# A change to a kernel

A Trainium2 kernel in raw Bass. Each change is traced through the code before it is run; then its result is given, and at the end why.

## The inputs

From the reference program:

~~~python
kernel_name = 'mk_metaformer_d4_conv_nhwc256_r2_9624d7'
~~~

The reference program's inputs, by name, type and shape:

~~~text
x: float32 [8, 32, 32, 128]
L0_conv_w1: float32 [128, 16]
L0_conv_b1: float32 [16]
L0_conv_w2: float32 [16, 128]
L0_conv_b2: float32 [128]
L0_conv_gamma: float32 [128]
L0_conv_beta: float32 [128]
L0_conv_moving_mean: float32 [128]
L0_conv_moving_var: float32 [128]
L0_ffn_gate_w: float32 [128, 8]
L0_ffn_gate_b: float32 [8]
L0_ffn_w1: float32 [8, 128, 512]
L0_ffn_b1: float32 [8, 512]
L0_ffn_w2: float32 [8, 512, 128]
L0_ffn_b2: float32 [8, 128]
L1_conv_W1: float32 [128, 32]
L1_conv_b1: float32 [32]
L1_conv_W2: float32 [32, 72]
L1_conv_b2: float32 [72]
L1_ffn_Wg: float32 [128, 8]
L1_ffn_bg: float32 [8]
L1_ffn_W1: float32 [8, 128, 512]
L1_ffn_b1: float32 [8, 512]
L1_ffn_W2: float32 [8, 512, 128]
L1_ffn_b2: float32 [8, 128]
L2_conv_base_weight: float32 [128, 128]
L2_conv_spline_weight: float32 [128, 128, 9]
L2_conv_spline_scaler: float32 [128, 128]
L2_conv_bn_base_gamma: float32 [128]
L2_conv_bn_base_beta: float32 [128]
L2_conv_bn_base_mean: float32 [128]
L2_conv_bn_base_var: float32 [128]
L2_conv_bn_spline_gamma: float32 [128]
L2_conv_bn_spline_beta: float32 [128]
L2_conv_bn_spline_mean: float32 [128]
L2_conv_bn_spline_var: float32 [128]
L2_ffn_gate_w: float32 [128, 8]
L2_ffn_gate_b: float32 [8]
L2_ffn_W1: float32 [8, 128, 256]
L2_ffn_b1: float32 [8, 256]
L2_ffn_W2: float32 [8, 256, 128]
L2_ffn_b2: float32 [8, 128]
L3_conv_W: float32 [128, 128]
L3_ffn_gate_w: float32 [128, 16]
L3_ffn_gate_b: float32 [16]
L3_ffn_w1: float32 [16, 128, 256]
L3_ffn_w2: float32 [16, 128, 256]
L3_ffn_w3: float32 [16, 256, 128]
~~~

## The kernel

This version passes the check below. Parts that the changes do not touch are left out, as marked.

~~~python
from contextlib import ExitStack
import numpy as np
import concourse.bass as bass
from concourse import mybir
ALU = mybir.AluOpType
ACT = mybir.ActivationFunctionType
AX = mybir.AxisListType
F32 = mybir.dt.float32
BF16 = mybir.dt.bfloat16
I32 = mybir.dt.int32
P = 128
C = 128
B, HH, WW = 8, 32, 32
IMG = HH * WW
N = B * IMG
NT = N // P
TPB = IMG // P
# ... lines 18 to 23 left out
FFN = [
    dict(E=8, F=512, K=1, over_chosen=False, act=ACT.Relu, gated=False, capacity=1280, guard=True),
# ... lines 26 to 32 left out
        self.base = 0
class Chain:
    def __init__(self, eng, sem, before):
        self.eng, self.sem, self.before, self.n = eng, sem, before, 0
    def note(self, ins):
        self.n += 1
        ins.then_inc(self.sem.h, 1)
    def settle(self):
        self.eng.wait_ge(self.sem.h, self.before + self.n)
    def link(self, ins):
        self.note(ins)
        self.settle()
# ... lines 45 to 66 left out
class Core:
    def __init__(self, nc, ctx, ins, out):
# ... lines 69 to 74 left out
        self.ch = sb("channel_major", [P, B * 34 * 34])
        self.rows0 = sb("rows_first_choice", [P, NT, ROW])
        self.rows1 = sb("rows_second_choice", [P, NT, ROW])
        self.wts = sb("expert_weights", [P, 12288])
        self.ps = ctx.enter_context(nc.psum_tensor("psum", [P, 8, BANK], F32))
# ... lines 80 to 93 left out
        self.eps3, self.eps5, self.eps6, self.eps7 = (self.eps[:, j:j + 1] for j in range(4))
# ... lines 95 to 164 left out
def finish_stats(dve, k, ch, tiles=slice(0, NT)):
# ... lines 166 to 169 left out
    ch.note(dve.tensor_tensor(var4, col(1), col(4), ALU.subtract))
# ... lines 171 to 174 left out
    ch.link(dve.scalar_tensor_tensor(out=var4, in0=spare, scalar=4.0 / C, in1=var4, op0=ALU.mult, op1=ALU.add))
def norm_mixer(k, layer):
# ... lines 177 to 185 left out
    def when(name, n):
        return s[name].h, s[name].base + n
    with ExitStack() as ctx, nc.Block() as block:
# ... lines 189 to 206 left out
        def _(dve):
            if layer == 0:
                dve.memset(k.ch[:], 0.0).then_inc(s["border_cleared"].h, 1)
            for b in range(B):
                ch = Chain(dve, s["norm_step"], s["norm_step"].base + b * per)
# ... lines 212 to 220 left out
            ch = Chain(dve, s["norm_step"], s["norm_step"].base + B * per)
# ... lines 222 to 224 left out
            dve.reciprocal(k.rstd[:], k.rstd[:]).then_inc(s["rstd_ready"].h, 1)
# ... lines 226 to 228 left out
            for b in range(B):
                for t in (b * TPB + j for j in range(TPB) if j % 4 != 3):
                    ins = dve.tensor_scalar(k.xn[:, t, :], k.x[:, t, :], k.mean[:, t:t + 1], k.rstd[:, t:t + 1],
                                            ALU.subtract, ALU.mult)
# ... lines 233 to 245 left out
        def _(act):
            act.wait_ge(*when("norm_step", B * per + STAT_OPS))
            act.activation(k.rstd[:], k.var4[:], ACT.Sqrt, bias=k.eps6, scale=0.25).then_inc(s["root_ready"].h, 1)
# ... lines 249 to 251 left out
            def normalise(b):
                for t in range(b * TPB + 3, (b + 1) * TPB, 4):
                    ins = act.activation(k.xn[:, t, :], k.x[:, t, :], ACT.Identity, scale=k.rstd[:, t:t + 1],
                                         bias=k.var4[:, t:t + 1])
                ins.then_inc(s["norm_rest"].h, 1)
            def keep(b):
# ... lines 258 to 261 left out
                else:
                    ins = act.activation(k.ch[:, b * IMG:(b + 1) * IMG], turned.rearrange("p a n -> p (a n)"), ACT.Copy)
# ... lines 264 to 289 left out
class Router:
    BANK_A, BANK_B = 6, 7
    def __init__(self, k, layer, ctx, mixed, mixed_ready, room=None, scalar_norm=False, halves=None, folded=None):
# ... lines 293 to 324 left out
        self.turned = sb("turned_rows", [P, IMG])
# ... lines 326 to 354 left out
    def when(self, name, n):
        return self.s[name].h, self.s[name].base + n
# ... lines 357 to 419 left out
    def reset(self, dve):
        k, E, lo = self.k, self.E, self.first_tiles
        ch = Chain(dve, self.s["route_reset"], self.s["route_reset"].base)
# ... lines 423 to 437 left out
    def add_half(self, dve, b, h):
        k = self.k
        ch = Chain(dve, self.s["add_step"], self.s["add_step"].base + b * self.stat_ops + h * (1 + TPB // 2))
# ... lines 441 to 447 left out
    def add(self, dve, b):
# ... lines 449 to 454 left out
        ch = Chain(dve, self.s["add_step"], self.s["add_step"].base + b * self.stat_ops)
# ... lines 456 to 467 left out
    def norm(self, dve, b):
        k, tiles = self.k, slice(b * TPB, (b + 1) * TPB)
        dve.wait_ge(*self.when("route_root", b + 1))
        dve.reciprocal(k.rstd[:, tiles], k.rstd[:, tiles]).then_inc(self.s["route_rstd"].h, 1)
        dve.wait_ge(*self.when("route_rstd", b + 1))
        for t in range(b * TPB, (b + 1) * TPB):
            ins = dve.tensor_scalar(k.rows0[:, t, 0:C], k.x[:, t, :], k.mean[:, t:t + 1], k.rstd[:, t:t + 1],
                                    ALU.subtract, ALU.mult)
        ins.then_inc(self.s["rows_ready"].h, 1)
        self.address(dve, b)
    def invert(self, dve, b):
        k, tiles = self.k, slice(b * TPB, (b + 1) * TPB)
        dve.wait_ge(*self.when("route_root", b + 1))
        dve.reciprocal(k.rstd[:, tiles], k.rstd[:, tiles]).then_inc(self.s["route_rstd"].h, 1)
# ... lines 482 to 490 left out
    def choose(self, dve, b):
        k, E, K = self.k, self.E, self.K
        lg, lg2, oh, top, ex, msk = self.lg, self.lg2, self.oh, self.top, self.ex, self.msk
        ch = Chain(dve, self.s["choose_step"], self.s["choose_step"].base + b * self.choose_ops)
# ... lines 495 to 507 left out
        if K == 2:
# ... lines 509 to 512 left out
            ch.note(dve.tensor_tensor(ex[:, :, E], top[:, 2, :], top[:, 0, :], ALU.subtract))
        else:
            dve.tensor_copy(msk[:, 0:TPB, :], oh[0][:]).then_inc(self.s["chosen"].h, 1)
        ch.note(dve.tensor_tensor(ex[:, :, 0:E], lg[:], self.over_e(top[:, 0, :]), ALU.subtract))
        assert ch.n == self.choose_ops, ch.n
    def place(self, dve, b):
# ... lines 519 to 521 left out
        ch = Chain(dve, self.s["place_step"], self.s["place_step"].base + b * self.place_ops)
# ... lines 523 to 539 left out
        ch.link(dve.reciprocal(w0, wsum[:, 0, :]))
# ... lines 541 to 555 left out
        ch.note(dve.scalar_tensor_tensor(out=self.seg_tmp[:, 0, 0:n], in0=here, scalar=mine, in1=self.seg_step[:, 0:n],
                                         op0=ALU.is_le, op1=ALU.mult, accum_out=tile))
        ch.link(dve.scalar_tensor_tensor(out=self.seg_tmp[:, 1, 0:n], in0=here, scalar=mine, in1=jumps,
                                         op0=ALU.is_le, op1=ALU.mult, accum_out=row))
# ... lines 560 to 562 left out
    def plan_first(self, dve):
        k, E = self.k, self.E
        whole = self.seg_len[:, 0:E]
        ch = Chain(dve, self.s["plan_step"], self.s["plan_step"].base)
# ... lines 567 to 574 left out
    def plan_second(self, dve):
        k, E, n = self.k, self.E, 2 * self.E
        whole, start, jump = self.seg_len[:, 0:E], self.seg_start, self.seg_jump
        ch = Chain(dve, self.s["plan_step"], self.s["plan_step"].base + self.plan_ops)
# ... lines 579 to 586 left out
        ch.note(dve.tensor_tensor(self.seg_len[:, E:n], self.ntf[:], whole, ALU.subtract))
        ch.link(dve.scalar_tensor_tensor(out=start[:, E:n], in0=whole, scalar=float(P), in1=start[:, 0:E], op0=ALU.mult,
                                         op1=ALU.add))
        ch.note(dve.tensor_tensor_scan(self.seg_end[:], self.seg_ones[:], self.seg_len[:], 0.0, ALU.mult, ALU.add))
        ch.link(dve.tensor_tensor(jump[:], start[:, 1:n + 1], start[:, 0:n], ALU.subtract))
        ch.link(dve.scalar_tensor_tensor(out=jump[:], in0=self.seg_len[:], scalar=float(-P), in1=jump[:], op0=ALU.mult,
                                         op1=ALU.add))
# ... lines 594 to 601 left out
    def root(self, act, b):
        k, tiles = self.k, slice(b * TPB, (b + 1) * TPB)
        act.wait_ge(*self.when("add_step", (b + 1) * self.stat_ops))
        act.activation(k.rstd[:, tiles], k.var4[:, tiles], ACT.Sqrt, bias=k.eps5,
                       scale=0.25).then_inc(self.s["route_root"].h, 1)
    def normalise(self, act, b):
        k = self.k
        act.wait_ge(*self.when("route_rstd", 2 * b + 2))
        for t in range(b * TPB, (b + 1) * TPB):
            ins = act.activation(k.rows0[:, t, 0:C], k.x[:, t, :], ACT.Identity, scale=k.rstd[:, t:t + 1],
                                 bias=k.var4[:, t:t + 1])
# ... lines 613 to 666 left out
def expert_weight_loads(k, layer):
    f = FFN[layer]
    E, F = f["E"], f["F"]
    _, _, w1, b1, w2, b2 = ffn_inputs(k, layer)
# ... lines 671 to 675 left out
    return [(first[:, :, 0:F], w1.rearrange("e c f -> c e f")),
            (first[:, :, F:2 * F], b1.rearrange("e c f -> c e f")),
# ... lines 678 to 692 left out
class Experts:
    PSX, PSH, PSY = 0, 2, 4
    HB = 4
    def __init__(self, k, layer, ctx, route):
# ... lines 697 to 703 left out
        self.b1, self.b2 = (None, None) if f["gated"] else (ffn_inputs(k, layer)[3], ffn_inputs(k, layer)[5])
# ... lines 705 to 726 left out
        if self.b2 is not None:
            self.b2rows, self.wb = room(0, E, C), room(0, 4, C)
            self.bcol = ctx.enter_context(nc.sbuf_tensor(f"bias_columns_{layer}", [P, E * J], F32))
    def when(self, name, n):
        return self.s[name].h, self.s[name].base + n
# ... lines 732 to 752 left out
    def sync_early(self, sp):
        if self.b1 is not None:
            sp.dma_start(self.bcol[:], self.b1.rearrange("e (j h) -> h (e j)", h=P),
# ... lines 756 to 837 left out
    def scalar(self, act):
# ... lines 839 to 845 left out
        def activate(t, u):
# ... lines 847 to 857 left out
            for j in range(self.J):
                cols = slice(j * P, (j + 1) * P)
                ins = act.activation(self.hs[:, u % self.HB, cols], k.ps[:, self.PSH + u % 2, cols], f["act"],
                                     bias=self.bcol[:, bass.ds(e * self.J + j, 1)])
# ... lines 862 to 889 left out
    def vector(self, dve):
# ... lines 891 to 919 left out
        def guard(t, u):
            clamped, odd, nan = (self.gm[:, 2 * j:2 * j + 2, :] for j in range(3))
            y, zeros = self.ys[:, u:u + 2, :], k.zeros[:].unsqueeze(1).to_broadcast([P, 2, C])
            ch = Chain(dve, self.s["guard_step"], self.s["guard_step"].base + t * 3)
            dve.wait_ge(*self.when("y_read", t + 2))
            ch.note(dve.tensor_scalar(clamped, y, 1e4, -1e4, ALU.min, ALU.max))
            ch.note(dve.scalar_tensor_tensor(out=odd, in0=y, scalar=0.0, in1=zeros, op0=ALU.mult, op1=ALU.not_equal))
            ch.note(dve.tensor_tensor(nan, y, y, ALU.not_equal))
            ch.settle()
            ch.note(dve.tensor_copy(self.carry[:, 0:1], k.zeros[:, 0:1]))
            ch.link(dve.copy_predicated(y, odd.bitcast(I32), clamped))
            ch.note(dve.tensor_copy(self.carry[:, 1:2], k.zeros[:, 0:1]))
            dve.copy_predicated(y, nan.bitcast(I32), zeros).then_inc(self.s["y_guarded"].h, 2)
            assert ch.n == 6
        add, norm, choose, place, plan = self.tail["dve"]
        def step(t, u, last):
            at = t if isinstance(t, int) else -1
            if not last and self.vector_copies:
                copy_weights(t + 1, (u + 1) % RING)
            if not last:
                copy_rows(t + 1, (u + 1) % RING)
            if at == add:
                route.add(dve, B - 1)
            if at == norm:
                (route.invert if route.scalar_norm else route.norm)(dve, B - 1)
            if at == choose:
                route.choose(dve, B - 1)
            if at == place:
                route.place(dve, B - 1)
            if at == plan:
                route.plan_second(dve)
            if self.gated:
                gate(t, u)
            if past(t, 2):
                scale(t - 2, (u - 2) % RING)
                if self.guard and u % 2:
                    guard(t - 3, (u - 3) % RING)
        dve.wait_ge(*route.when("table_loaded", 32))
        dve.wait_ge(self.s_row[0].h, self.s_row[0].base + 16)
        if self.vector_copies:
            self.weights_here(dve)
            copy_weights(0, 0)
        copy_rows(0, 0)
        self.tiles(dve, step)
        for t in (self.T - 2, self.T - 1):
            scale(t, t % RING)
        if self.guard:
            guard(self.T - 2, (self.T - 2) % RING)
    def gpsimd(self, pool):
        k, route, T = self.k, self.route, self.T
        last = pool.to_reg(N * self.K - 1)
        start = self.tail["send"]
        for t in range(T):
            u = t % RING
            if t == start:
                route.slots_known(pool, B - 1)
            if 0 <= t - start < TPB:
                route.send_tile(pool, B - 1, t - start)
            pool.wait_ge(*self.when("y_guarded" if self.guard else "y_read", t + 1))
            pool.indirect_dma_start(
                out=k.returned[0:N * self.K, :],
                out_offset=bass.IndirectOffsetOnAxis(ap=self.rt[:, u, C:C + 1].bitcast(I32), axis=0),
                in_=self.ys[:, u, :], in_offset=None, bounds_check=last, oob_is_err=False).then_inc(self.s_out[u].h, 16)
        for u in range(RING):
            pool.wait_ge(self.s_out[u].h, self.s_out[u].base + 16 * self.uses[u])
    def done(self):
        k, T = self.k, self.T
        k.advance(x_turned=T, x_copied=T, w_copied=0 if self.vector_copies else T, hidden_ready=T, act_ready=T,
                  y_ready=T, y_read=T, weights_loaded=self.loads)
        if self.gated:
            k.advance(gated_ready=T)
        if self.guard:
            k.advance(guard_step=3 * T, y_guarded=T)
        if self.b2 is not None:
            k.advance(bias_columns=16, bias_rows=16, bias_weighted=T)
        for r in range(RING):
            self.s_row[r].base += 16 * self.uses[r]
            self.s_out[r].base += 16 * self.uses[r]
def load_columns(sp, sem, dst, vectors):
    for j, v in enumerate(vectors):
        sp.dma_start(dst[:, j:j + 1], v.rearrange("(c a) -> c a", a=1)).then_inc(sem.h, 16)
def mixer_fractal(k):
# ... lines 1002 to 1008 stand in the diff
    slope_scale = 0.1 / LN2
    norm_scale = slope_scale * float(np.sqrt(5.0) * LN2)
    ch4 = k.ch[:].rearrange("p (b h w) -> p b h w", b=B, h=34)
    inner = ch4[:, :, 1:33, 1:33]
    slope = k.flat(k.rows0).rearrange("p (b n) -> p b n", b=B)[:, :, 0:IMG]
    energy = k.mixed.rearrange("p (b n) -> p b n", b=B)
    with ExitStack() as ctx, nc.Block() as block:
        def sb(name, shape, dt=F32):
            return ctx.enter_context(nc.sbuf_tensor(name, shape, dt))
        w = k.wts[:]
        taken = 0
        def grid(rows, cols):
            nonlocal taken
            at, taken = taken, taken + rows * cols
            return w[:, at:at + rows * cols].rearrange("p (h w) -> p h w", w=cols)
        wide2, s2, wide4, s4, wide8, s8 = (grid(r, c) for r, c in ((34, 33), (33, 37), (37, 35), (35, 43), (43, 39),
                                                                   (40, 40)))
        assert taken <= 9216
        log_store = sb("logs", [P, 4 * IMG + 8 * WW])
        logs = log_store[:, 0:4 * IMG].rearrange("p (a n) -> p a n", a=4)
        wide16 = log_store[:, 3 * IMG:].rearrange("p (h w) -> p h w", w=WW)
        s16 = wide16[:, 0:HH, :]
        minus = sb("minus_identity", [P, P])
        contrast = [k.ps[:, 2 * j:2 * j + 2, :].rearrange("p a n -> p (a n)") for j in range(3)]
        sqr = [w[:, 10240:11264], w[:, 11264:12288], w[:, 9216:10240]]
        vec = sb("mix_vectors", [P, 8])
        w1 = sb("squeeze_w", [P, RED])
        w2 = sb("excite_w", [RED, P])
        b1 = sb("squeeze_b", [RED, 1])
        rng = sb("range", [P, 2, B])
        rngall = sb("range_all", [P, 2, B])
        inv = sb("range_inverse", [P, B])
        lowest = sb("lowest", [P, B])
        sums = sb("slope_sums", [P, B])
        sq = sb("squeezed", [P, B])
        hid = sb("squeeze_hidden", [RED, B])
        exc = sb("excite", [P, B])
        bn = sb("bn_scale", [P, 4])
        def fold(pe, b):
            for t in range(TPB):
                pe.matmul(k.ps[:, 6 + t // 4, (t % 4) * P:(t % 4 + 1) * P], k.ident[:], k.x[:, b * TPB + t, :],
                          start=(t % 4 == 0), stop=False, skip_group_check=True)
            pe.wait_ge(*when("mix_excited", b + 1))
            for t in range(TPB):
                pe.matmul(k.ps[:, 6 + t // 4, (t % 4) * P:(t % 4 + 1) * P], logs[:, 2 + b % 2, t * P:(t + 1) * P],
                          k.ident[:], start=False, stop=False, skip_group_check=True)
            pe.wait_ge(*when("mix_used", b + 1))
            for t in range(TPB):
                ins = pe.matmul(k.ps[:, 6 + t // 4, (t % 4) * P:(t % 4 + 1) * P], energy[:, b, t * P:(t + 1) * P], minus[:],
                                start=False, stop=True, skip_group_check=True)
            return ins
        route = Router(k, 0, ctx, None, None, room=w[:, 8192:10024], scalar_norm=True, folded=fold)
        ex = Experts(k, 0, ctx, route)
        @block.sync
        def _(sp):
            load_columns(sp, s["mix_loaded"], vec, [i["L0_conv_b2"], i["L0_conv_gamma"], i["L0_conv_beta"],
                                                    i["L0_conv_moving_mean"], i["L0_conv_moving_var"]])
            sp.dma_start(w1[:], i["L0_conv_w1"]).then_inc(s["mix_loaded"].h, 16)
            sp.dma_start(w2[:], i["L0_conv_w2"]).then_inc(s["mix_loaded"].h, 16)
            sp.dma_start(b1[:], i["L0_conv_b1"].rearrange("(c a) -> c a", a=1)).then_inc(s["mix_loaded"].h, 16)
            sp.wait_ge(*when("mix_loaded", 16 * 8))
            sp.wait_ge(*when("mix_logs", 4 * B))
            ex.sync_early(sp)
            route.load_gate(sp)
            route.load_weights(sp)
            ex.sync(sp)
        BOX = 9
        PRE = 6
        def picture(v):
            return v.rearrange("p (h w) -> p h w", w=WW)
        @block.vector
        def _(dve):
            ch = Chain(dve, s["mix_v"], s["mix_v"].base)
            dve.tensor_scalar(minus[:], k.ident[:], -1.0, None, ALU.mult).then_inc(s["mix_minus"].h, 1)
# ... lines 1083 to 1088 stand in the diff
            ch.link(dve.reciprocal(inv[:], inv[:]))
            ch.link(dve.tensor_scalar(lowest[:], rngall[:, 1, :], -1.0, None, ALU.mult))
            assert ch.n == PRE
            def make_slope(b):
                dve.wait_ge(*when("mix_squares", 5 * b + 3))
                dve.scalar_tensor_tensor(out=slope[:, b, :], in0=contrast[0], scalar=3.0, in1=slope[:, b, :], op0=ALU.mult,
                                         op1=ALU.add, accum_out=sums[:, b:b + 1]).then_inc(s["mix_sim"].h, 1)
            def make_energy(b):
                c2 = Chain(dve, s["mix_energy"], s["mix_energy"].base + b * 3)
                dve.wait_ge(*when("mix_squares", 5 * b + 4))
                c2.link(dve.tensor_tensor(sqr[0], sqr[0], sqr[1], ALU.add))
                c2.link(dve.tensor_tensor(sqr[0], sqr[0], sqr[2], ALU.add))
                dve.wait_ge(*when("mix_squares", 5 * (b + 1)))
                c2.link(dve.tensor_tensor(energy[:, b, :], sqr[0], energy[:, b, :], ALU.mult))
            for b in range(B):
                ch = Chain(dve, s["mix_v"], s["mix_v"].base + PRE + b * BOX)
                if b == 0:
                    dve.wait_ge(*when("mix_zeroed", 1))
                ch.link(dve.tensor_scalar(inner[:, b], inner[:, b], lowest[:, b:b + 1], inv[:, b:b + 1],
                                          ALU.subtract, ALU.mult))
                def across(out, src, shift):
                    cols = out.shape[2]
                    ch.link(dve.tensor_tensor(out, src[:, :, 0:cols], src[:, :, shift:shift + cols], ALU.add))
                def down(out, src, shift):
                    rows = out.shape[1]
                    ch.link(dve.tensor_tensor(out, src[:, 0:rows, :], src[:, shift:shift + rows, :], ALU.add))
                across(wide2[:, 1:33, :], ch4[:, b, 1:33, :], 1)
                if b:
                    dve.wait_ge(*when("mix_logs", 4 * b - 3))
                down(s2[:, :, 2:35], wide2, 1)
                across(wide4[:, 2:35, :], s2, 2)
                if b:
                    dve.wait_ge(*when("mix_logs", 4 * b - 2))
                down(s4[:, :, 4:39], wide4, 2)
                if b:
                    make_slope(b - 1)
                across(wide8[:, 4:39, :], s4, 4)
                if b:
                    dve.wait_ge(*when("mix_logs", 4 * b - 1))
                down(s8[:, 0:39, 0:39], wide8, 4)
                if b:
                    dve.wait_ge(*when("mix_contrast", 3 * b))
                across(wide16, s8, 8)
                down(s16, wide16, 8)
                assert ch.n == BOX
# ... lines 1134 to 1166 stand in the diff
                assert c2.n == BLEND
                dve.tensor_tensor(at, logs[:, 0, :], logs[:, 1, :], ALU.mult).then_inc(s["mix_used"].h, 1)
                if b:
                    route.place(dve, b - 1)
            ex.vector(dve)
        @block.gpsimd
        def _(pool):
            pool.wait_ge(*when("mix_range", 1))
            pool.partition_all_reduce(rngall[:].rearrange("p a b -> p (a b)"), rng[:].rearrange("p a b -> p (a b)"), P,
                                      bass.bass_isa.ReduceOp.max).then_inc(s["mix_allmax"].h, 1)
            route.send_most(pool)
            ex.gpsimd(pool)
# ... lines 1179 to 1184 stand in the diff
                if b and j == 0:
                    act.wait_ge(*when("mix_contrast", 3 * b))
                act.activation(logs[:, j, :].rearrange("p (h w) -> p h w", w=WW), views[j], ACT.Ln,
# ... lines 1188 to 1194 stand in the diff
                    if j == 1:
                        act.activation(slope[:, b, :], contrast[1], ACT.Copy).then_inc(s["mix_squares"].h, 1)
            def square_slope(b):
                act.wait_ge(*when("mix_sim", b + 1))
                act.activation(energy[:, b, :], slope[:, b, :], ACT.Square, scale=norm_scale).then_inc(s["mix_squares"].h, 1)
            for b in range(B):
                if b:
                    squares(b - 1)
                for j in range(3):
                    log(b, j)
                if b:
                    square_slope(b - 1)
# ... lines 1207 to 1224 stand in the diff
                               bias=bn[:, 2:3]).then_inc(s["mix_sig"].h, 1)
                act.wait_ge(*when("mix_sig", 2 * b + 1))
                act.activation(slope[:, b, :], slope[:, b, :], ACT.Square, scale=norm_scale).then_inc(s["mix_sig"].h, 1)
                if b >= 2:
# ... lines 1229 to 1234 stand in the diff
                    route.keep_sum(act, b - 1)
                    route.root(act, b - 1)
# ... lines 1237 to 1242 stand in the diff
            ex.scalar(act)
        @block.tensor
        def _(pe):
            pe.wait_ge(*when("mix_minus", 1))
            plus = k.ident[:]
            terms = {1: ((plus, 2), (minus[:], 1)), 0: ((plus, 3), (minus[:], 0)),
                     2: ((plus, 3), (plus, 0), (minus[:], 2), (minus[:], 1))}
            for b in range(B):
                pe.wait_ge(*when("mix_logs", 4 * b + 3))
                if b:
                    pe.wait_ge(*when("mix_squares", 5 * b))
                    pe.wait_ge(*when("mix_sim", b))
                for n, (j, parts) in enumerate(terms.items()):
                    if n == 1:
                        pe.wait_ge(*when("mix_logs", 4 * b + 4))
                    for half in range(2):
                        for m, (weights, scale) in enumerate(parts):
                            ins = pe.matmul(k.ps[:, 2 * j + half, :], weights,
                                            logs[:, scale, half * BANK:(half + 1) * BANK],
                                            start=(m == 0), stop=(m == len(parts) - 1))
                    ins.then_inc(s["mix_contrast"].h, 1)
            pe.wait_ge(*when("mix_loaded", 16 * 8))
            pe.wait_ge(*when("mix_prep", 1))
            pe.wait_ge(*when("mix_squares", 5 * B))
            pe.matmul(k.ps[0:RED, 0, 0:B], w1[:], sq[:], start=True, stop=True).then_inc(s["mix_mm"].h, 1)
            pe.wait_ge(*when("mix_excite", 1))
            pe.matmul(k.ps[:, 1, 0:B], w2[:], hid[:], start=True, stop=True).then_inc(s["mix_mm"].h, 1)
            for b in range(B - 1):
                route.turn_back(pe, b)
                route.turn_rows(pe, b)
                route.gate(pe, b)
                route.rank(pe, b)
            ex.tensor(pe)
    ex.done()
    route.done()
def mixer_involution(k):
    nc, i = k.nc, k.ins
    RED = i["L1_conv_W1"].shape[1]
    TAPS = 9
    GROUPS = i["L1_conv_W2"].shape[1] // TAPS
    GC = C // GROUPS
    PER = 2 * TAPS
    names = ("inv_loaded", "inv_prep", "inv_bias", "inv_ones", "inv_hidden", "inv_part", "inv_rest", "inv_kernel", "inv_product",
             "inv_sum", "inv_stored")
    s = {n: k.sem(n) for n in names}
    loads = 16 * (4 * 2 + 2)
    PREP = 1 + 5 + 8 + 3 + 1
    def when(name, n):
        return s[name].h, s[name].base + n
    ch4 = k.ch[:].rearrange("p (b h w) -> p b h w", b=B, h=34)
    with ExitStack() as ctx, nc.Block() as block:
        def sb(name, shape, dt=F32):
            return ctx.enter_context(nc.sbuf_tensor(name, shape, dt))
        tail = slice(7 * TPB * ROW, 7 * TPB * ROW + 2 * BANK)
        hidden_parts = k.flat(k.rows0)[:, tail].bitcast(BF16).rearrange("p (x a n) -> p x a n", x=2, a=2)
        hid_a, hid_b = hidden_parts[:, 0], hidden_parts[:, 1]
        rest = sb("hidden_rest", [P, BANK])
        prods = [k.flat(k.rows1)[:, tail][:, 0:BANK], k.flat(k.rows1)[:, tail][:, BANK:2 * BANK]]
        used = 2 * FFN[1]["E"] * FFN[1]["F"]
        spans = k.wts[:, used:used + TAPS * C].bitcast(BF16).rearrange("p (x n) -> p x n", x=2)
        span_a, span_b = spans[:, 0], spans[:, 1]
        gather = k.wts[:, used + TAPS * C:used + 2 * TAPS * C].rearrange("p (t c) -> p t c", t=TAPS)
        left = used + 2 * TAPS * C
        mixed_first = k.wts[:, left:left + IMG]
        prods.append(k.wts[:, left + IMG:left + IMG + BANK])
        prods.append(sb("last_product", [P, BANK])[:])
        bias_row = k.flat(k.rows1)[0:1, 0:TAPS * C]
        def mixed(b):
            return mixed_first if b == 0 else k.ch[:, (b - 1) * 34 * 34:(b - 1) * 34 * 34 + IMG]
        route = Router(k, 1, ctx, mixed, lambda b: (s["inv_stored"], s["inv_stored"].base + 2 * (b + 1)))
        ex = Experts(k, 1, ctx, route)
        w1 = sb("reduce_w", [P, RED])
        w1r = sb("reduce_w_four_times", [P, 4, RED])
        w2 = sb("span_w", [P, GROUPS * TAPS])
        w2p = sb("span_w_parts", [P, 5, GROUPS * TAPS], BF16)
        b2row = sb("span_b_row", [1, GROUPS * TAPS])
        b1 = sb("reduce_b", [P, 1])
        b2 = sb("span_b", [P, TAPS])
        @block.sync
        def _(sp):
            for g in range(4):
                rows = slice(RED * g, RED * (g + 1))
                sp.dma_start(w2[rows, :], i["L1_conv_W2"]).then_inc(s["inv_loaded"].h, 16)
                sp.dma_start(b1[rows, :], i["L1_conv_b1"].rearrange("(c a) -> c a", a=1)).then_inc(s["inv_loaded"].h, 16)
# ... lines 1327 to 1393 left out
        def _(act):
            act.wait_ge(*when("inv_loaded", loads))
            def bias(b, half):
# ... lines 1397 to 1400 left out
                act.activation(hid_a[:, half, :], k.ps[:, 0, :], ACT.Identity, bias=b1[:]).then_inc(s["inv_part"].h, 1)
                act.wait_ge(*when("inv_part", 5 * h + 1))
                act.activation(hid_b[0:RED, half, :], hid_a[0:RED, half, :], ACT.Copy).then_inc(s["inv_part"].h, 1)
                act.wait_ge(*when("inv_rest", 3 * h + 1))
                act.activation(hid_b[RED:2 * RED, half, :], rest[RED:2 * RED, :], ACT.Copy).then_inc(s["inv_part"].h, 1)
                act.activation(hid_a[2 * RED:P, half, :], rest[2 * RED:P, :], ACT.Copy).then_inc(s["inv_part"].h, 1)
                act.activation(hid_b[2 * RED:3 * RED, half, :], rest[2 * RED:3 * RED, :], ACT.Copy).then_inc(s["inv_part"].h, 1)
# ... lines 1408 to 1411 left out
            bias(0, 0)
            for b in range(B):
                if b:
                    route.root(act, b - 1)
                bias(b, 1)
# ... lines 1417 to 1421 left out
                if b + 1 < B:
                    bias(b + 1, 0)
# ... lines 1424 to 1426 left out
        def _(dve):
            dve.wait_ge(*when("inv_loaded", loads))
            dve.tensor_copy(w1r[:], w1[:].unsqueeze(1).to_broadcast([P, 4, RED])).then_inc(s["inv_prep"].h, 1)
            ch = Chain(dve, s["inv_prep"], s["inv_prep"].base + 1)
            ch.link(dve.tensor_copy(w2p[:, 0, :], w2[:]))
            ch.link(dve.tensor_tensor(w2[:], w2[:], w2p[:, 0, :], ALU.subtract))
            ch.link(dve.tensor_copy(w2p[:, 1, :], w2[:]))
            ch.link(dve.tensor_tensor(w2[:], w2[:], w2p[:, 1, :], ALU.subtract))
            ch.link(dve.tensor_copy(w2p[:, 2, :], w2[:]))
            for x, parts in ((3, (0, 1, 0, 1)), (4, (2, 0, 2, 1))):
                for g, part in enumerate(parts):
                    rows = slice(RED * g, RED * (g + 1))
# ... lines 1439 to 1449 left out
            def leave(b, half):
# ... lines 1451 to 1454 left out
                dve.scalar_tensor_tensor(out=rest[:], in0=k.ps[:, 0, :], scalar=b1[:], in1=hid_a[:, half, :], op0=ALU.add,
                                         op1=ALU.subtract).then_inc(s["inv_rest"].h, 1)
            def third(b, half):
                dve.wait_ge(*when("inv_part", 5 * (2 * b + half) + 5))
                g1, g3 = slice(RED, 2 * RED), slice(3 * RED, P)
                dve.tensor_tensor(hid_b[g1, half, :], rest[g1, :], hid_b[g1, half, :], ALU.subtract).then_inc(s["inv_rest"].h, 1)
                dve.tensor_tensor(hid_b[g3, half, :], rest[g3, :], hid_a[g3, half, :], ALU.subtract).then_inc(s["inv_rest"].h, 1)
# ... lines 1462 to 1482 left out
def mixer_spline(k):
# ... lines 1484 to 1491 left out
    def when(name, n):
        return s[name].h, s[name].base + n
    with ExitStack() as ctx, nc.Block() as block:
# ... lines 1495 to 1501 left out
        vec = sb("spline_vectors", [P, 8])
        bn = sb("spline_bn", [P, 2, 4])
# ... lines 1504 to 1508 left out
        room = k.wts[:, used:used + 8 * IMG].rearrange("p (a n) -> p a n", n=IMG)
# ... lines 1510 to 1512 left out
        route = Router(k, 2, ctx, lambda b: k.ch[:, b * IMG:(b + 1) * IMG],
# ... lines 1514 to 1516 left out
        def _(sp):
            load_columns(sp, s["spl_loaded"], vec, [i[f"L2_conv_bn_{a}_{b}"] for a in ("base", "spline")
# ... lines 1519 to 1534 left out
        def _(dve):
            ch = Chain(dve, s["spl_v"], s["spl_v"].base)
# ... lines 1537 to 1544 left out
            ch.note(dve.tensor_tensor(slopes, spw[:, :, 5:9], spw[:, :, 1:5], ALU.subtract))
# ... lines 1546 to 1553 left out
            for j in range(2):
                g, bt, mn = (vec[:, 4 * j + a:4 * j + a + 1] for a in range(3))
                ch.link(dve.reciprocal(bn[:, j, 1:2], bn[:, j, 0:1]))
                ch.link(dve.tensor_tensor(bn[:, j, 1:2], bn[:, j, 1:2], g, ALU.mult))
                ch.link(dve.tensor_tensor(bn[:, j, 2:3], bn[:, j, 1:2], mn, ALU.mult))
                ch.link(dve.tensor_tensor(bn[:, j, 2:3], bt, bn[:, j, 2:3], ALU.subtract))
            ch.note(dve.scalar_tensor_tensor(out=level[:, 0:1], in0=level[:, 0:1], scalar=bn[:, 1, 1:2], in1=bn[:, 1, 2:3],
                                             op0=ALU.mult, op1=ALU.add))
            dve.tensor_scalar(combined[:].rearrange("p t c -> p (t c)"), combined[:].rearrange("p t c -> p (t c)"),
                              bn[:, 1, 1:2], None, ALU.mult).then_inc(s["spl_combined"].h, 1)
            ch.note(dve.tensor_reduce(rng[:, 0:1], k.ch[:, 0:N], AX.X, ALU.min))
            ch.link(dve.tensor_reduce(rng[:, 1:2], k.ch[:, 0:N], AX.X, ALU.max))
            ch.link(dve.tensor_tensor(rng[:, 1:2], rng[:, 1:2], rng[:, 0:1], ALU.subtract))
            ch.link(dve.tensor_scalar(rng[:, 1:2], rng[:, 1:2], 1e-7, None, ALU.add))
            ch.note(dve.reciprocal(rng[:, 2:3], rng[:, 1:2]))
            ch.link(dve.tensor_scalar(bend[:], bend[:], rng[:, 1:2], rng[:, 0:1], ALU.mult, ALU.add))
            k.spline_pre = ch.n
            def bends(b):
                if b >= 2:
                    dve.wait_ge(*when("spl_used", b - 1))
                for j in range(BENDS):
                    dve.tensor_scalar(basis(b)[:, j, :], k.ch[:, b * IMG:(b + 1) * IMG], bend[:, j:j + 1], 0.0,
                                      ALU.subtract, ALU.max).then_inc(s["spl_basis"].h, 1)
            def add_base(b):
# ... lines 1578 to 1580 left out
                dve.scalar_tensor_tensor(out=k.ch[:, b * IMG:(b + 1) * IMG], in0=both, scalar=level[:, 1:2],
# ... lines 1582 to 1584 left out
            dve.tensor_tensor(level[:, 1:2], level[:, 0:1], k.ps[:, 0, 0:1], ALU.subtract).then_inc(s["spl_level"].h, 1)
# ... lines 1586 to 1597 left out
        def _(act):
            act.wait_ge(*when("spl_loaded", 16 * 11))
            for j in range(2):
                act.activation(bn[:, j, 0:1], vec[:, 4 * j + 3:4 * j + 4], ACT.Sqrt, bias=k.eps3).then_inc(s["spl_root"].h, 1)
# ... lines 1602 to 1606 left out
            for b in range(B):
# ... lines 1608 to 1612 left out
                act.activation(silu[:, b % 2, :], k.ps[:, 0:2, :].rearrange("p a n -> p (a n)"), ACT.Silu, scale=bn[:, 0, 1:2],
                               bias=bn[:, 0, 2:3]).then_inc(s["spl_silu"].h, 1)
# ... lines 1615 to 1619 left out
        def _(pe):
# ... lines 1621 to 1626 left out
            def half(b, h):
                return k.ch[:, b * IMG + h * BANK:b * IMG + (h + 1) * BANK]
# ... lines 1629 to 1657 left out
def mixer_attention(k):
# ... lines 1659 to 1662 left out
    def when(name, n):
        return s[name].h, s[name].base + n
# ... lines 1665 to 1668 left out
    with ExitStack() as ctx, nc.Block() as block:
# ... lines 1670 to 1673 left out
        val = k.flat(k.rows1).rearrange("p (b n) -> p b n", b=B)[:, :, 0:IMG]
# ... lines 1675 to 1695 left out
        def _(act):
# ... lines 1697 to 1700 left out
            def root(b):
                v = ssq[:, b * TPB:(b + 1) * TPB]
                act.wait_ge(*when("att_norm", 2 * b + 1))
                act.activation(v, v, ACT.Sqrt).then_inc(s["att_root"].h, 1)
            def values(b, u):
# ... lines 1706 to 1709 left out
                act.activation(xft[:, b * IMG:(b + 1) * IMG], k.ps[:, 2 * u:2 * u + 2, :].rearrange("p a n -> p (a n)"),
# ... lines 1711 to 1719 left out
            for g in range(STEPS):
# ... lines 1721 to 1723 left out
                act.activation(rel[:, g % 3, :], k.ps[:, g % 4, :], ACT.Relu).then_inc(s["att_relu"].h, 1)
# ... lines 1725 to 1727 left out
        def _(dve):
# ... lines 1729 to 1735 left out
            for b in range(B):
# ... lines 1737 to 1743 left out
                dve.reciprocal(v, v).then_inc(s["att_norm"].h, 1)
# ... lines 1745 to 1760 left out
        def _(pe):
            pe.wait_ge(*when("att_loaded", 16))
            def values(b, u):
                if past(b, 2):
                    pe.wait_ge(*when("att_copied", b - 1))
                for t in range(TPB):
                    bank, at = 4 + 2 * u + t // 4, (t % 4) * P
                    ins = pe.matmul(k.ps[:, bank, at:at + P], xft[:, bass.ds(b * IMG + t * P, P)], w[:],
# ... lines 1769 to 1778 left out
            def sim(g):
# ... lines 1780 to 1782 left out
                pe.matmul(k.ps[:, g % 4, :], xft[:, b * IMG + j * P:b * IMG + (j + 1) * P],
                          xft[:, b * IMG + h * BANK:b * IMG + (h + 1) * BANK], start=True, stop=True).then_inc(s["att_sim"].h, 1)
# ... lines 1785 to 1862 left out
~~~

## The check

Each version is built for the chip and then run in the instruction-level simulator with its race detector on. The run must end, and the outputs must be finite and agree with the reference within bounds. A version can fail by a data race, a semaphore race, a deadlock, NaN or inf, wrong values, a read of memory that it has not written, or a refusal by the build. The simulator fills memory that was never written with NaN and refuses most reads of bytes that still belong to an earlier tile.

## Change 1, to the kernel above

~~~diff
--- before.py
+++ after.py
@@ -1002,7 +1002,7 @@
     nc, i = k.nc, k.ins
     RED = i["L0_conv_w1"].shape[1]
     names = ("mix_loaded", "mix_v", "mix_range", "mix_allmax", "mix_logs", "mix_contrast", "mix_squares", "mix_energy",
-             "mix_sq1", "mix_prep", "mix_zeroed", "mix_mm", "mix_excite", "mix_sig", "mix_root", "mix_excited", "mix_sim", "mix_used", "mix_minus")
+             "mix_sq1", "mix_bn", "mix_prep", "mix_zeroed", "mix_mm", "mix_excite", "mix_sig", "mix_root", "mix_excited", "mix_sim", "mix_used", "mix_minus")
     s = {n: k.sem(n) for n in names}
     def when(name, n):
         return s[name].h, s[name].base + n
@@ -1083,6 +1083,14 @@
             ch.note(dve.tensor_reduce(rng[:, 0, :], inner, AX.XY, ALU.max))
             ch.link(dve.tensor_reduce(rng[:, 1, :], inner, AX.XY, ALU.min))
             dve.tensor_scalar(rng[:, 1, :], rng[:, 1, :], -1.0, None, ALU.mult).then_inc(s["mix_range"].h, 1)
+            bnc = Chain(dve, s["mix_bn"], s["mix_bn"].base)
+            dve.wait_ge(*when("mix_loaded", 16 * 8))
+            dve.wait_ge(*when("mix_sq1", 1))
+            bnc.link(dve.reciprocal(bn[:, 1:2], bn[:, 0:1]))
+            bnc.link(dve.tensor_tensor(bn[:, 1:2], bn[:, 1:2], vec[:, 1:2], ALU.mult))
+            bnc.link(dve.tensor_tensor(bn[:, 2:3], bn[:, 1:2], vec[:, 3:4], ALU.mult))
+            bnc.note(dve.tensor_tensor(bn[:, 2:3], vec[:, 2:3], bn[:, 2:3], ALU.subtract))
+            bnc.note(dve.tensor_scalar(bn[:, 3:4], bn[:, 1:2], slope_scale, None, ALU.mult))
             dve.wait_ge(*when("mix_allmax", 1))
             ch.link(dve.tensor_tensor(inv[:], rngall[:, 0, :], rngall[:, 1, :], ALU.add))
             ch.link(dve.tensor_scalar(inv[:], inv[:], 1e-7, None, ALU.add))
@@ -1134,33 +1142,28 @@
                 if b:
                     make_energy(b - 1)
             make_slope(B - 1)
+            dve.wait_ge(*when("mix_sim", B))
+            dve.tensor_scalar(sq[:], sums[:], slope_scale / IMG, None, ALU.mult).then_inc(s["mix_prep"].h, 1)
             make_energy(B - 1)
-            ch = Chain(dve, s["mix_prep"], s["mix_prep"].base)
-            dve.wait_ge(*when("mix_sim", B))
-            dve.wait_ge(*when("mix_loaded", 16 * 8))
-            ch.link(dve.tensor_scalar(sq[:], sums[:], slope_scale / IMG, None, ALU.mult))
-            dve.wait_ge(*when("mix_sq1", 1))
-            ch.link(dve.reciprocal(bn[:, 1:2], bn[:, 0:1]))
-            ch.link(dve.tensor_tensor(bn[:, 1:2], bn[:, 1:2], vec[:, 1:2], ALU.mult))
-            ch.link(dve.tensor_tensor(bn[:, 2:3], bn[:, 1:2], vec[:, 3:4], ALU.mult))
-            ch.link(dve.tensor_tensor(bn[:, 2:3], vec[:, 2:3], bn[:, 2:3], ALU.subtract))
-            ch.link(dve.tensor_scalar(bn[:, 3:4], bn[:, 1:2], slope_scale, None, ALU.mult))
-            dve.wait_ge(*when("mix_excite", 2))
             route.reset(dve)
             BLEND = 3
             for b in range(B):
                 at, sig = energy[:, b, :], sqr[b % 2]
                 c2 = Chain(dve, s["mix_sim"], s["mix_sim"].base + B + b * BLEND)
-                dve.wait_ge(*when("mix_excited", b + 1))
-                if b:
-                    dve.wait_ge(*when("mix_used", b))
-                c2.note(dve.tensor_tensor(logs[:, 1, :], logs[:, 2 + b % 2, :], sig, ALU.subtract))
-                if b:
+                def difference():
+                    dve.wait_ge(*when("mix_excited", b + 1))
+                    if b:
+                        dve.wait_ge(*when("mix_used", b))
+                    c2.note(dve.tensor_tensor(logs[:, 1, :], logs[:, 2 + b % 2, :], sig, ALU.subtract))
+                if b:
+                    difference()
                     route.add(dve, b - 1)
                     route.invert(dve, b - 1)
                 dve.wait_ge(*when("mix_root", 2 * b + 2))
                 c2.link(dve.reciprocal(logs[:, 0, :], at))
                 dve.wait_ge(*when("mix_sig", 2 * b + 2))
+                if b == 0:
+                    difference()
                 c2.link(dve.tensor_tensor(logs[:, 0, :], slope[:, b, :], logs[:, 0, :], ALU.mult))
                 if b:
                     route.choose(dve, b - 1)
@@ -1179,6 +1182,8 @@
         @block.scalar
         def _(act):
             views = (s2[:, 1:33, 3:35], s4[:, 2:34, 6:38], s8[:, 4:36, 4:36], s16)
+            act.wait_ge(*when("mix_loaded", 16 * 8))
+            act.activation(bn[:, 0:1], vec[:, 4:5], ACT.Sqrt, bias=k.eps3).then_inc(s["mix_sq1"].h, 1)
             act.activation(w[:, 0:taken], k.zeros[:, 0:1].to_broadcast([P, taken]), ACT.Copy).then_inc(s["mix_zeroed"].h, 1)
             def log(b, j):
                 act.wait_ge(*when("mix_v", PRE + b * BOX + 1 + 2 * (j + 1)))
@@ -1188,7 +1193,7 @@
                                bias=k.eps7).then_inc(s["mix_logs"].h, 1)
             def squares(b):
                 if b:
-                    act.wait_ge(*when("mix_energy", 3 * b))
+                    act.wait_ge(*when("mix_energy", 3 * b - 1))
                 for j, scale in ((1, 0.5 ** 0.5), (0, 0.5 ** 0.5), (2, 0.5)):
                     act.wait_ge(*when("mix_contrast", 3 * b + (1, 0, 2).index(j) + 1))
                     act.activation(sqr[j], contrast[j], ACT.Square, scale=scale).then_inc(s["mix_squares"].h, 1)
@@ -1207,18 +1212,12 @@
                 log(b, 3)
             squares(B - 1)
             square_slope(B - 1)
-            act.wait_ge(*when("mix_loaded", 16 * 8))
-            act.activation(bn[:, 0:1], vec[:, 4:5], ACT.Sqrt, bias=k.eps3).then_inc(s["mix_sq1"].h, 1)
-            act.wait_ge(*when("mix_mm", 1))
-            act.activation(hid[:], k.ps[0:RED, 0, 0:B], ACT.Relu, bias=b1[:]).then_inc(s["mix_excite"].h, 1)
-            act.wait_ge(*when("mix_mm", 2))
-            act.activation(exc[:], k.ps[:, 1, 0:B], ACT.Sigmoid, bias=vec[:, 0:1]).then_inc(s["mix_excite"].h, 1)
-            act.wait_ge(*when("mix_energy", 3 * B))
-            act.wait_ge(*when("mix_prep", 6))
-            def gates(b):
+            def roots(b):
+                act.wait_ge(*when("mix_energy", 3 * (b + 1)))
                 act.activation(energy[:, b, :], energy[:, b, :], ACT.Sqrt).then_inc(s["mix_root"].h, 1)
                 act.wait_ge(*when("mix_root", 2 * b + 1))
                 act.activation(energy[:, b, :], energy[:, b, :], ACT.Identity, bias=k.eps7).then_inc(s["mix_root"].h, 1)
+            def gates(b):
                 if b >= 2:
                     act.wait_ge(*when("mix_used", b - 1))
                 act.activation(sqr[b % 2], slope[:, b, :], ACT.Sigmoid, scale=bn[:, 3:4],
@@ -1229,6 +1228,14 @@
                     act.wait_ge(*route.when("mix_turned", b - 1))
                 act.activation(picture(logs[:, 2 + b % 2, :]), inner[:, b], ACT.Copy,
                                scale=exc[:, b:b + 1]).then_inc(s["mix_excited"].h, 1)
+            roots(0)
+            act.wait_ge(*when("mix_mm", 1))
+            act.activation(hid[:], k.ps[0:RED, 0, 0:B], ACT.Relu, bias=b1[:]).then_inc(s["mix_excite"].h, 1)
+            act.wait_ge(*when("mix_bn", 5))
+            act.wait_ge(*when("mix_mm", 2))
+            act.activation(exc[:], k.ps[:, 1, 0:B], ACT.Sigmoid, bias=vec[:, 0:1]).then_inc(s["mix_excite"].h, 1)
+            act.wait_ge(*when("mix_excite", 2))
+            act.wait_ge(*when("mix_energy", 3 * B))
             gates(0)
             for b in range(B):
                 if b:
@@ -1237,6 +1244,7 @@
                     route.normalise(act, b - 1)
                     route.keep_rows(act, b - 1)
                 if b + 1 < B:
+                    roots(b + 1)
                     gates(b + 1)
                 if b:
                     route.exp(act, b - 1)
~~~

### Trace

1. The hunks in order.
- Names: adds semaphore `mix_bn`.
- Vector prologue: five batch-norm operations on `bn` now run between the range step and `mix_allmax`, counted on `mix_bn`.
- After the box loop: `sq` is written right after `make_slope(B - 1)`, with `mix_prep` now reaching 1. The old chain and its wait on `mix_excite` are gone. In the blend, `difference()` comes later for b = 0.
- Scalar prologue: the wait on `mix_loaded` and the Sqrt into `bn[:, 0:1]` come first.
- `squares(b)`: wait on `mix_energy` drops from `3 * b` to `3 * b - 1`; touches `sqr` and `slope`.
- Scalar tail: `roots` is split from `gates`. `roots(0)` precedes the squeeze matmul's Relu, and later roots come one image ahead of the blend.

2. Can the early batch-norm block deadlock? ScalarE's first wait is `mix_loaded` at 16 * 8 = 128. SP issues five vector columns, w1, w2 and b1, which is eight loads, before its own waits. So 128 arrives without any help from VectorE. The Sqrt raises `mix_sq1` to 1, and VectorE passes. GpSimd's reduction needs only `mix_range`, which VectorE raises before this block. No cycle forms.

3. Are the `bn` values ordered? The reciprocal, product and mean product are linked, so each waits for its own completion (counts 1, 2, 3). Then `bn[:, 2:3]` is read and rewritten (4), and `bn[:, 3:4]` is computed from the settled `bn[:, 1:2]` (5). ScalarE executes `act.wait_ge(*when("mix_bn", 5))` before `gates(0)`. The two noted operations write different columns, so they need no order between them. `vec` is covered by VectorE's own wait for 128. The operands are [P, 1] columns in SBUF with one full partition range, which is legal.

4. `mix_prep` used to reach 6 and now reaches 1. PE waits for 1, and the ScalarE wait for 6 is removed. `sq` reads `sums` after `wait_ge(mix_sim, B)`, and the eighth `make_slope` raises that to 8. The squeeze matmul writes bank 0 after `mix_prep` 1 (slope reads of banks 0 and 1 done) and after `mix_squares` 40 (all squares done). That place holds.

5. Now the weakened wait. `make_energy(b)` counts three completions:
- 3b + 1: `sqr[0]` += `sqr[1]`;
- 3b + 2: `sqr[0]` += `sqr[2]`;
- 3b + 3: `energy[:, b, :]` = `sqr[0]` * `energy[:, b, :]`.
`squares(b)` waits for 3b - 1, which is 3(b - 1) + 2, the second addition of image b - 1. The third operation of that image, which still reads `sqr[0]`, is no longer covered. `squares(b)` then writes in the order `(1, 0, 2)`: `sqr[1]`, the copy into `slope[:, b, :]`, then `sqr[0]`. The `sqr[1]` and `sqr[2]` writes are safe, since both reads finished by count 3b - 1. The question is whether something else orders the `sqr[0]` write after the multiply.

6. First trip, b = 1. VectorE, at the end of iteration 1, calls `make_energy(0)`: additions to counts 1 and 2, then `wait_ge(mix_squares, 5)`, then the multiply reading `sqr[0]`, count 3. ScalarE in iteration 1 does `squares(0)` (four increments), logs 0 to 2 of image 1, `square_slope(0)` (fifth), log 3 of image 1. In iteration 2 it calls `squares(1)`: wait `mix_energy` 2, wait `mix_contrast` 4, write `sqr[1]`, copy the slope, wait `mix_contrast` 5, write `sqr[0]`.
Could `mix_contrast` 5 imply the multiply? PE for image 1 waits `mix_logs` 7, `mix_squares` 5, `mix_sim` 1 and then `mix_logs` 8. Log 3 of image 1 waits for `mix_v` at PRE + 9 + 9, the last box operation of image 1. VectorE issues that before `make_energy(0)`. `mix_sim` 1 is `make_slope(0)`, also before it. None carries the completion of the multiply.

7. Does the multiply's own wait order it? `mix_squares` 5 makes it start after `square_slope(0)`. That bounds its start, and ScalarE goes on from there to log 3 and `squares(1)`. So the multiply's read of `sqr[0]` and the Square's write of `sqr[0]` run on two engines with no semaphore between them. The Trainium skill's big picture page says engines run in parallel and are ordered only through semaphores, and calls unsynced access to the same memory a hazard. The log and two activations before the write make a late multiply unlikely in time, but elapsed time is not an order.

8. Middle trip, b = 4: `squares(4)` waits `mix_energy` 11, while the multiply of image 3 is count 12. Contrast 14 depends on `mix_logs` 20, `mix_squares` 20 and `mix_sim` 4, none after count 12. Last trip, b = 7: wait 20, multiply 21. `squares(7)` follows log 3 of image 7 directly, with `make_energy(6)` after the box of image 7. The same gap occurs seven times. `mix_energy` is next waited on in `roots(0)`, for 3, after all squares.

9. The blend reordering, briefly. For b = 0 the chain on `mix_sim` settles the reciprocal at B + 1; `difference()` notes B + 2 and the product settles B + 3, so the count stays `BLEND`. `difference()` reads `sqr[0]` and `logs[:, 2]` after `mix_excited` 1. `gates(0)` writes `sqr[0]` only after `mix_energy` 24, so the tail is safe. `roots(b + 1)` works on `energy[:, b + 1, :]`, a slot the blend of image b does not touch, and `mix_root` counts stay in order 2b + 1, 2b + 2. ScalarE waits on `mix_excite` 2 before reading `exc`.

10. The removed `mix_excite` wait stood before `route.reset(dve)`, most of whose body is left out; nothing is concluded from it.

11. Weighing: the values would most likely come out right in timing, and no hang is visible. The unordered pair on `sqr[0]` is present in the semaphore graph on every schedule from `squares(1)` on, and precedes everything in the tail. The forecast is a data race between VectorE's energy multiply and ScalarE's next Square.

Verdict before the run: it fails with a data race (chance of passing: 5 in 100).

### Result

The version failed with a data race.

~~~text
RaceCondition: Single-core race (core 0)
WRITE(expert_weights) without proper synchronization with prior op READ(expert_weights) which is DVE instruction #169, but this WRITE is only synchronized with DVE instructions through #168.
Prior Instruction I-1525 : DVE TensorTensor wait:S[mix_squares]>=5 out=[dt.float32@rows_second_choice_set:[[8320, 128], [1, 1024]]] in=[dt.float32@expert_weights_set+10240:[[12288, 128], [1, 1024]], dt.float32@rows_second_choice_set:[[8320, 128], [1, 1024]]] op=AluOpType.mult  update:S[mix_energy]++1
Current Instruction I-3666 : ACT Activation wait:S[mix_contrast]>=5 out=[dt.float32@expert_weights_set+10240:[[12288, 128], [1, 1024]]] in=[dt.float32@psum_set:[[4096, 128], [1, 1024]], 0, 0.7071067811865476, 0] func=ActivationFunctionType.Square  update:S[mix_squares]++1
~~~

## Trying a fix

Steps 5 to 7 found it: DVE #169 (I-1525) is image 0's multiply, I-3666 is `squares(1)` writing `sqr[0]` at offset 10240, and #168 is count 2, admitted by `3 * b - 1`. Only `sqr[0]` needs count `3 * b`; guarding that write keeps `sqr[1]` early.

~~~diff
--- before.py
+++ after.py
@@ -1196,4 +1196,6 @@
                     act.wait_ge(*when("mix_energy", 3 * b - 1))
                 for j, scale in ((1, 0.5 ** 0.5), (0, 0.5 ** 0.5), (2, 0.5)):
+                    if b and j == 0:
+                        act.wait_ge(*when("mix_energy", 3 * b))
                     act.wait_ge(*when("mix_contrast", 3 * b + (1, 0, 2).index(j) + 1))
                     act.activation(sqr[j], contrast[j], ACT.Square, scale=scale).then_inc(s["mix_squares"].h, 1)
~~~

The new wait covers the multiply before `sqr[0]` is overwritten, in all seven images. It cannot deadlock: the multiply needs only `mix_squares` `5 * b`, raised by `square_slope(b - 1)` before `squares(b)`. No count changes, and `mix_energy` increments are linked in order. The remaining risk is a fault in the tail that the first one hid, likely around `route.reset(dve)`, whose left-out body now runs without the `mix_excite` wait. Chance of passing: 85 in 100.

The patched version passed the check.

The run confirms that the added wait cures the reported race and that no fault shows behind it; the patched version was not run on a chip. The early start remains for `sqr[1]` and the slope copy; `sqr[2]`, queued behind `sqr[0]`, gives it up. "needs only `mix_squares`" is too narrow: VectorE reaches the multiply after its box and additions, with their own waits. The risk at `route.reset` was a guess at left-out lines.

## Why change 1 failed

The rule comes from the Trainium skill's big-picture page: engines run in parallel, and only semaphores order their accesses to shared memory. An overwrite on another engine has to be ordered, directly or through other waits, after the buffer's earlier readers.

Before the change, the wait on `3 * b` ahead of all three Squares covered that reader.

On a chip the same pair is unordered, and by that page it is a real hazard. An overwritten `sqr[0]` would corrupt the energy, though log 3 and two activations stand between, so a late multiply is unlikely (not run).

The trace in hindsight. Step 5 decided it, by counting the three completions per image; step 6 then named the pair that the message prints. The counts hold when recounted: 12 against 11 at b = 4, 21 against 20 at b = 7, and seven such gaps, for b = 1 to 7. The report bears out steps 6 and 7: no indirect path through PE carries the multiply's completion. The patched version keeps the rest of the change, so the early batch-norm block and the blend reordering of steps 2 to 4 and 9 pass the check together, though no run tested either alone. Step 11's view that the values would most likely be right was not tested. Step 10 rightly concluded nothing from left-out lines.

To carry over. When a change lowers the count of a cross-engine wait that protects reused buffers, list every operation that reads each buffer and check that each overwrite is still ordered, by that wait or through others, after all earlier readers of that buffer, not only after the last operation that wrote it.
